# A change to a kernel

A Trainium2 kernel in raw Bass. Each change is traced through the code before it is run; then its result is given, and at the end why.

## The inputs

The reference program's inputs, by name, type and shape:

~~~text
x: float32 [32, 256, 256]
ctx_512: float32 [32, 120, 128]
L0_attn_x_r: float32 [256]
L0_attn_x_w: float32 [256]
L0_attn_x_k: float32 [256]
L0_attn_x_v: float32 [256]
L0_attn_x_a: float32 [256]
L0_attn_x_g: float32 [256]
L0_attn_k_k: float32 [256]
L0_attn_k_a: float32 [256]
L0_attn_r_k: float32 [16, 16]
L0_attn_W_r: float32 [256, 256]
L0_attn_W_k: float32 [256, 256]
L0_attn_W_v: float32 [256, 256]
L0_attn_W_o: float32 [256, 256]
L0_attn_w_lora_a: float32 [256, 64]
L0_attn_w_lora_b: float32 [64, 256]
L0_attn_w_lora_bias: float32 [256]
L0_attn_a_lora_a: float32 [256, 64]
L0_attn_a_lora_b: float32 [64, 256]
L0_attn_a_lora_bias: float32 [256]
L0_attn_g_lora_a: float32 [256, 128]
L0_attn_g_lora_b: float32 [128, 256]
L0_attn_g_lora_bias: float32 [256]
L0_attn_gn_weight: float32 [256]
L0_attn_gn_bias: float32 [256]
L0_xattn_Wq: float32 [256, 256]
L0_xattn_bq: float32 [256]
L0_xattn_Wk: float32 [128, 256]
L0_xattn_bk: float32 [256]
L0_xattn_Wv: float32 [128, 256]
L0_xattn_bv: float32 [256]
L0_xattn_Wo: float32 [256, 256]
L0_xattn_bo: float32 [256]
L0_ffn_moe_router: float32 [256, 8]
L0_ffn_moe_w13: float32 [8, 256, 1024]
L0_ffn_moe_w2: float32 [8, 512, 256]
~~~

## The kernel

This version passes the check below. Parts that the changes do not touch are left out, as marked.

~~~python
from contextlib import ExitStack
import concourse.bass as bass
from concourse import mybir
F32 = mybir.dt.float32
U32 = mybir.dt.uint32
I32 = mybir.dt.int32
ALU = mybir.AluOpType
ACT = mybir.ActivationFunctionType
AX = mybir.AxisListType
P = 128
B, T, C, H, D = 32, 256, 256, 16, 16
CC = C // P
TT = T // P
NT = B * TT
Q = P // B
HQ = H // Q
G = HQ * D
NC6 = 6
A_, B_, K_, V_, W_, R_ = range(NC6)
RL = 64
RG = 128
LKV, CD = 120, 128
NE, MD = 8, 512
SLOTT = 2 * B * T // P + NE
# ... lines 25 to 31 stand in the diff
def decoder_kernel(nc, d, out):
    ctx = ExitStack()
    with ctx:
        def dram(name, shape):
            return nc.dram_tensor(name, shape, F32, kind="Internal").ap()
        coef_d = dram("coef_d", (B, Q, T, NC6 * G))
        bg_d = dram("bg_d", (B * T, 2 * C))
        o_d = dram("o_d", (B, Q, T, G))
        xs_d = dram("xs_d", (NE * CAP + P, RW))
        x2_d = dram("x2_d", (B * T + P, C))
        def sb(name, shape, dt=F32):
            return ctx.enter_context(nc.sbuf_tensor(name, shape, dt))
        ident = sb("ident", [P, P])
        nident = sb("nident", [P, P])
        w13 = sb("w13", [P, NE * CC * 2 * MD])
        s_const = nc.alloc_semaphore("s_const")
        s_w13 = nc.alloc_semaphore("s_w13")
        zero = sb("zero", [P, RW])
        ids = sb("ids", [P, NT + 1], I32)
        constants(nc, ident, nident, zero, ids, x2_d, s_const)
        mark = nc.snapshot_sems()
        project(nc, d, ident, coef_d, bg_d)
        reuse_semaphores(nc, mark)
        scan(nc, d, ident, nident, coef_d, o_d, w13, s_w13)
        w2 = sb("w2", [P, NE * (MD // P), C])
        pair_experts = sb("pair_experts", [1, SLOTT // 2], I32)
        tile_rows = sb("tile_rows", [1, SLOTT], I32)
        s_w2 = nc.alloc_semaphore("s_w2")
        mark = nc.snapshot_sems()
        attend(nc, d, ident, zero, ids, o_d, bg_d, x2_d, xs_d, w2, s_w2, pair_experts, tile_rows)
        reuse_semaphores(nc, mark)
        experts(nc, ident, w13, w2, s_w13, s_w2, pair_experts, tile_rows, xs_d, x2_d)
# ... lines 64 to 67 left out
def constants(nc, ident, nident, zero, ids, x2_d, s_const):
    s_spare = nc.alloc_semaphore("s_spare")
    with nc.Block() as block:
        @block.gpsimd
        def _(pool):
            pool.memset(zero[:], 0.0).then_inc(s_const, 1)
            pool.memset(ident[:], 0.0).then_inc(s_const, 1)
            pool.wait_ge(s_const, 2)
            pool.affine_select(out=ident[:], in_=ident[:], compare_op=ALU.not_equal, fill=1.0, base=0,
# ... lines 77 to 89 left out
def project(nc, d, ident, coef_d, bg_d):
    ctx = ExitStack()
    with ctx:
        def sb(name, shape, dt=F32):
            return ctx.enter_context(nc.sbuf_tensor(name, shape, dt))
        def ps(name, shape):
            return ctx.enter_context(nc.psum_tensor(name, shape, F32))
        def sem(name):
            return nc.alloc_semaphore(name)
        MIX = ("r", "k", "v", "w", "a")
        w_rkv = sb("w_rkv", [P, 3, CC, C])
        w_lora = sb("w_lora", [P, 2, CC, 2 * RL])
        lora_raw = sb("lora_raw", [P, CC, 2 * RL])
        mix_w = sb("mix_w", [P, len(MIX), CC])
        omx = sb("omx", [P, len(MIX), CC])
        wa_b = sb("wa_b", [P, 2 * C])
        wr_t = sb("wr_t", [P, CC, C])
        ga = sb("ga", [P, CC, RG])
        w_rg = sb("w_rg", [P, CC, RG])
        g_b = sb("g_b", [P, C])
        bias_wa = sb("bias_wa", [P, 2, C])
        bias_g = sb("bias_g", [P, C])
        kk_row = sb("kk_row", [P, C])
        ka_row = sb("ka_row", [P, C])
        oma_row = sb("oma_row", [P, C])
        rk_row = sb("rk_row", [P, C])
        x_in = sb("x_in", [P, 2, TT, C])
        x_t = sb("x_t", [P, 2, CC, 1 + T])
        delta = sb("delta", [P, CC, T])
        mixed = sb("mixed", [P, 2, 3, CC, T])
        th = sb("th", [P, 2, T])
        sg = sb("sg", [P, 2, T])
        za = sb("za", [P, TT, 2 * C])
        wa = sb("wa", [P, 2, TT, 2 * C])
        kk0 = sb("kk0", [P, 2, TT, C])
        sq = sb("sq", [P, TT, C])
        ss = sb("ss", [P, TT, H])
        lss = sb("lss", [P, TT, H])
        inv = sb("inv", [P, TT, H])
        kk = sb("kk", [P, TT, C])
# ... lines 130 to 136 stand in the diff
        bs = sb("bs", [P, TT, H])
        coef = sb("coef", [P, 2, TT, Q, NC6, G])
        gate = sb("gate", [P, 2, TT, C])
        bonus = sb("bonus", [P, 2, TT, C])
        xt_p = ps("xt_p", [P, CC, T])
        l_p = ps("l_p", [P, 2, T])
        rv_p = ps("rv_p", [P, 2, C])
        kg_p = ps("kg_p", [P, 2, C])
        wa_p = ps("wa_p", [P, 2 * C])
        e12_p = [ps(f"e12_p{i}", [P, 2, C]) for i in range(TT)]
        ew_p = ps("ew_p", [P, TT, C])
        wld, wload = sem("p_wld"), sem("p_wload")
        zeroed, omx_ok, prep, wrt, wrt_ok, wrg, wrg_ok = (
            sem(n) for n in ("p_zeroed", "p_omx", "p_prep", "p_wrt", "p_wrt_ok", "p_wrg", "p_wrg_ok"))
        x_ld = [sem(f"p_x_ld{i}") for i in range(2)]
        stored = [sem(f"p_stored{i}") for i in range(2)]
        g_st = [sem(f"p_g_st{i}") for i in range(2)]
        bonus_st = [sem(f"p_bonus_st{i}") for i in range(2)]
        (xt, xt_ok, dlt, mix_ok, lora, th_ok, rv, g_m, wa_m, za_ok, kk0_ok, sq_ok, ss_ok, kk_ok,
         k_ok, g_ok, bs_ok, rv_ok, wa_ok, k_cp, u0_ok, u_ok, rr0_ok, rr_ok, b_ok, bonus_ok) = (
            sem("p_" + n) for n in (
                "xt", "xt_ok", "dlt", "mix_ok", "lora", "th_ok", "rv", "g_m", "wa_m", "za_ok", "kk0_ok",
                "sq_ok", "ss_ok", "kk_ok", "k_ok", "g_ok", "bs_ok", "rv_ok", "wa_ok", "k_cp",
                "u0_ok", "u_ok", "rr0_ok", "rr_ok", "b_ok", "bonus_ok"))
# ... lines 161 to 166 stand in the diff
            return v if len(v.shape) == 1 else v.rearrange("h d -> (h d)")
        def heads(ap):
            return ap.rearrange("p (h e) -> p h e", h=H)
        def over(ap):
            return ap.unsqueeze(2).broadcast_to([P, H, D])
        def hq(ap):
            return ap.rearrange("p (q g) -> p q g", q=Q)
        def wait(eng, sem_, value):
            if not (isinstance(value, int) and value <= 0):
                eng.wait_ge(sem_, value)
        def batches(eng, body):
            for b in range(2):
                body(b, b, 0, True, b >= 1, True, False)
            with eng.Fori(1, B // 2 - 1) as i:
                for s in range(2):
                    body(eng.snap(i * 2 + s), s, i, True, True, True, True)
            for b in range(B - 2, B + 2):
                body(b, b % 2, b // 2, b < B - 1, b <= B, b < B, True)
        with nc.Block() as block:
            @block.tensor
            def _(pe):
                pe.wait_ge(wload, 1)
                for m in range(CC):
                    for c in range(CC):
                        last = pe.transpose(xt_p[:, m, c * P:(c + 1) * P], w_rkv[:, 0, c, m * P:(m + 1) * P], ident[:])
                last.then_inc(wrt, 1)
                pe.wait_ge(wrt_ok, 1)
                for c in range(CC):
                    for m in range(CC):
                        last = pe.matmul(l_p[:, 0, c * RG:(c + 1) * RG], wr_t[:, m, c * P:(c + 1) * P], ga[:, m],
                                         start=m == 0, stop=m == CC - 1)
                last.then_inc(wrg, 1)
                pe.wait_ge(wrg_ok, 1)
                pe.wait_ge(prep, 1)
                def turn_x(b, s, k):
                    pe.wait_ge(x_ld[s], (k + 1) * 16)
                    wait(pe, mix_ok, b)
                    for t in range(TT):
                        for c in range(CC):
                            last = pe.transpose(xt_p[:, c, t * P:(t + 1) * P], x_in[:, s, t, c * P:(c + 1) * P], ident[:])
                    last.then_inc(xt, 1)
                def loras(b, s):
                    pe.wait_ge(xt_ok, b + 1)
                    wait(pe, th_ok, b * 2)
                    for sh in range(2):
                        for c in range(CC):
                            pe.matmul(l_p[:, 0], w_lora[:, sh, c], x_t[:, s, c, 1 - sh:1 - sh + T],
                                      start=sh == 0 and c == 0, stop=sh == 1 and c == CC - 1)
                    pe.wait_ge(mix_ok, b + 1)
                    for c in range(CC):
                        last = pe.matmul(l_p[:, 1], w_rg[:, c], mixed[:, s, 0, c], start=c == 0, stop=c == CC - 1)
                    last.then_inc(lora, 1)
                def decays(b):
# ... lines 220 to 231 stand in the diff
                def key_gate(b, s, t):
                    tok = slice(t * P, (t + 1) * P)
                    wait(pe, k_cp, b * TT + t)
                    for c in range(CC):
                        pe.matmul(kg_p[:, 0], mixed[:, s, 1, c, tok], w_rkv[:, 1, c], start=c == 0, stop=c == CC - 1)
                    pe.wait_ge(th_ok, b * 2 + 2)
                    pe.matmul(kg_p[:, 1], sg[:, s, tok], g_b[:], start=True, stop=True).then_inc(g_m, 1)
                def receptance_value(b, s, t):
                    tok = slice(t * P, (t + 1) * P)
                    wait(pe, rv_ok, b * TT + t)
                    for n, half in ((0, 0), (2, 1)):
                        for c in range(CC):
                            last = pe.matmul(rv_p[:, half], mixed[:, s, n, c, tok], w_rkv[:, n, c],
                                             start=c == 0, stop=c == CC - 1)
                    last.then_inc(rv, 1)
                def products(b, s, i, more, prev, cur, tail):
                    if more:
                        turn_x(b + 1, 1 - s, i + s)
                    if cur:
                        pe.wait_ge(th_ok, b * 2 + 1)
                        decay_gate(b, s, 0)
                        key_gate(b, s, 0)
                    if prev:
                        decays(b - 1)
                    if cur:
                        receptance_value(b, s, 0)
                        decay_gate(b, s, 1)
                        key_gate(b, s, 1)
                    if more:
                        loras(b + 1, 1 - s)
                    if cur:
                        receptance_value(b, s, 1)
                pe.wait_ge(cum_ok, CUMS)
                turn_x(0, 0, 0)
                loras(0, 0)
                batches(pe, products)
            @block.scalar
            def _(act):
                act.wait_ge(wrt, 1)
                act.copy(wr_t[:], xt_p[:]).then_inc(wrt_ok, 1)
                act.wait_ge(wrg, 1)
                act.copy(w_rg[:].rearrange("p c n -> p (c n)"), l_p[:, 0]).then_inc(wrg_ok, 1)
                act.wait_ge(zeroed, 2)
                def leave_x(b, s):
                    act.wait_ge(xt, b + 1)
                    wait(act, lora, b - 1)
                    wait(act, mix_ok, b - 1)
                    act.copy(x_t[:, s, :, 1:1 + T], xt_p[:]).then_inc(xt_ok, 1)
                def leave_loras(b, s):
                    act.wait_ge(lora, b + 1)
                    wait(act, wa_m, (b - 1) * TT)
                    act.activation(th[0:RL, s], l_p[0:RL, 0], ACT.Tanh)
                    act.copy(th[RL:P, s], l_p[RL:P, 0]).then_inc(th_ok, 1)
# ... lines 285 to 291 stand in the diff
                def norms(b):
                    act.wait_ge(ssc_ok, b + 1)
                    act.activation(lss[:], ss[:], ACT.Ln, scale=SS_UP).then_inc(lss_ok, 1)
                    act.wait_ge(lss_ok, b + 1)
                    wait(act, kk_ok, b * TT)
                    act.activation(inv[:], lss[:], ACT.Exp, scale=-0.5).then_inc(inv_ok, 1)
                def exps(b, s):
                    act.wait_ge(lcw, b + 1)
# ... lines 300 to 310 stand in the diff
                    act.copy(coef[:, s, t, :, K_], hq(kg_p[:, 0])).then_inc(k_cp, 1)
                    act.wait_ge(kk0_ok, n)
                    wait(act, ss_ok, n - TT)
                    act.activation(sq[:, t], kk0[:, s, t], ACT.Square).then_inc(sq_ok, 1)
                def leave_receptance_value(b, s, t):
                    act.wait_ge(rv, b * TT + t + 1)
                    act.wait_ge(bonus_ok, (b + 1) * TT)
                    act.copy(r_raw[:, s, t], rv_p[:, 0])
                    act.copy(coef[:, s, t, :, V_], hq(rv_p[:, 1])).then_inc(rv_ok, 1)
                def sigmoids(b, s):
                    wait(act, u0_ok, b * 4 - 6)
                    wait(act, ae_ok, (b - 1) * TT)
                    for t in range(TT):
                        act.wait_ge(za_ok, b * TT + t + 1)
                        act.activation(wa[:, s, t], za[:, t], ACT.Sigmoid).then_inc(wa_ok, 1)
                def rows(b, s, i, more, prev, cur, tail):
                    if prev:
                        logs(b - 1, 1 - s)
                        leave_receptance_value(b - 1, 1 - s, 1)
                        norms(b - 1)
                    if more:
                        leave_x(b + 1, 1 - s)
                    if cur:
                        act.wait_ge(stored[s], (i + 1) * 32)
                        wait(act, rr_ok, (b - 1) * TT)
                        leave_key(b, s, 0)
                    if prev:
# ... lines 338 to 348 left out
            def _(sp):
                for n, name in enumerate(("W_r", "W_k", "W_v")):
                    sp.dma_start(w_rkv[:, n], d["L0_attn_" + name].rearrange("(c p) n -> p c n", p=P)).then_inc(wld, 16)
                sp.dma_start(lora_raw[:, :, 0:RL], d["L0_attn_w_lora_a"].rearrange("(c p) n -> p c n", p=P)).then_inc(wld, 16)
                sp.dma_start(lora_raw[:, :, RL:], d["L0_attn_a_lora_a"].rearrange("(c p) n -> p c n", p=P)).then_inc(wld, 16)
                sp.dma_start(ga[:], d["L0_attn_g_lora_a"].rearrange("(c p) n -> p c n", p=P)).then_inc(wld, 16)
                sp.dma_start(g_b[:], d["L0_attn_g_lora_b"]).then_inc(wld, 16)
                for n, m in enumerate(MIX):
                    sp.dma_start(mix_w[:, n], vec("x_" + m).rearrange("(c p) -> p c", p=P), allow_slow_non_contiguous=True).then_inc(wld, 16)
# ... lines 358 to 376 left out
                def store_coef(b, s):
                    for t in range(TT):
                        n = b * TT + t + 1
                        sp.wait_ge(exp_ok, n)
# ... lines 381 to 383 left out
                        sp.wait_ge(k_ok, n)
                        sp.wait_ge(b_ok, n)
                        sp.dma_start(coef_d[bass.ds(b, 1), :, t * P:(t + 1) * P].rearrange("o q t f -> t (o q) f"),
                                     coef[:, s, t].rearrange("p q n g -> p q (n g)")).then_inc(stored[s], 16)
                def store(b, s, i, more, prev, cur, tail):
                    if not (isinstance(b, int) and b + 2 >= B):
                        load_x(b + 2, s)
                    if tail:
                        store_bonus(b - 2, s)
                    if cur:
                        store_gate(b, s)
                    if prev:
                        store_coef(b - 1, 1 - s)
                load_x(0, 0)
                load_x(1, 1)
                batches(sp, store)
                for s in range(2):
                    for done in (stored[s], g_st[s], bonus_st[s]):
                        sp.wait_ge(done, 32 * (B // 2 + 1))
            @block.vector
            def _(dve):
                dve.memset(wa_b[:], 0.0).then_inc(zeroed, 1)
                dve.memset(x_t[:, :, :, 0:1], 0.0).then_inc(zeroed, 1)
                for s in range(2):
                    dve.sem_inc(stored[s], 32)
                    dve.sem_inc(g_st[s], 32)
                    dve.sem_inc(bonus_st[s], 32)
                dve.wait_ge(wload, 1)
                dve.tensor_scalar(omx[:], mix_w[:], -1.0, 1.0, ALU.mult, ALU.add).then_inc(omx_ok, 1)
                dve.tensor_scalar(oma_row[:], ka_row[:], -1.0, 1.0, ALU.mult, ALU.add)
                dve.wait_ge(omx_ok, 1)
# ... lines 415 to 422 stand in the diff
                    dve.tensor_tensor(delta[:], x_t[:, s, :, 0:T], xt_p[:], ALU.subtract).then_inc(dlt, 1)
                    dve.wait_ge(dlt, b + 1)
                    wait(dve, rv, (b - 1) * TT)
                    for n in range(3):
                        for c in range(CC):
                            last = dve.scalar_tensor_tensor(mixed[:, s, n, c], delta[:, c], mix_w[:, n, c:c + 1],
                                                            xt_p[:, c], ALU.mult, ALU.add)
                    last.then_inc(mix_ok, 1)
                def unit_keys(b, s):
                    dve.wait_ge(inv_ok, b + 1)
                    wait(dve, b_ok, b * TT)
                    for t in range(TT):
                        dve.scalar_tensor_tensor(heads(kk[:, t]), heads(kk0[:, s, t]), SS_UP ** 0.5, over(inv[:, t]),
                                                 ALU.mult, ALU.mult).then_inc(kk_ok, 1)
                def rates(b, s):
                    dve.wait_ge(ei_ok, b * TT + TT)
                    for t in range(TT):
                        dve.tensor_tensor(ae[:, t], wa[:, s, t, C:2 * C], ew_p[:, t], ALU.mult).then_inc(ae_ok, 1)
                def receptances(b, s):
# ... lines 442 to 447 stand in the diff
                        dve.tensor_tensor(coef[:, s, t, :, A_], hq(kk[:, t]), hq(e12_p[t][:, 1]), ALU.mult).then_inc(a_ok, 1)
                def keys(b, s):
# ... lines 450 to 460 stand in the diff
                        dve.wait_ge(rr_ok, b * TT + t + 1)
                        dve.tensor_reduce(bs[:, t], heads(rr[:, t]), AX.X, ALU.add).then_inc(bs_ok, 1)
                def biased(b, t):
                    dve.wait_ge(wa_m, b * TT + t + 1)
                    wait(dve, wa_ok, b * TT + t + 1 - TT)
                    dve.tensor_tensor(za[:, t], wa_p[:], bias_wa[:].rearrange("p k c -> p (k c)"), ALU.add).then_inc(za_ok, 1)
                def key_gate(b, s, t):
                    dve.wait_ge(g_m, b * TT + t + 1)
                    wait(dve, sq_ok, (b - 1) * TT)
                    dve.tensor_tensor(kk0[:, s, t], kg_p[:, 0], kk_row[:], ALU.mult).then_inc(kk0_ok, 1)
                    dve.tensor_tensor(gate[:, s, t], kg_p[:, 1], bias_g[:], ALU.add).then_inc(g_ok, 1)
                def squares(b):
                    wait(dve, lss_ok, b)
                    for t in range(TT):
                        dve.wait_ge(sq_ok, b * TT + t + 1)
                        dve.tensor_reduce(ss[:, t], heads(sq[:, t]), AX.X, ALU.add).then_inc(ss_ok, 1)
                    dve.wait_ge(ss_ok, b * TT + TT)
                    dve.tensor_scalar(ss[:], ss[:], 1e-24, None, ALU.max).then_inc(ssc_ok, 1)
                def rows(b, s, i, more, prev, cur, tail):
                    if tail:
                        bonus_sums(b - 2)
                    if cur:
# ... lines 483 to 488 stand in the diff
                        dve.wait_ge(stored[1 - s], (i + s) * 32)
                        unit_keys(b - 1, 1 - s)
                        rates(b - 1, 1 - s)
                        receptances(b - 1, 1 - s)
                    if cur:
                        biased(b, 1)
                    if prev:
                        removals(b - 1, 1 - s)
                    if cur:
                        key_gate(b, s, 1)
                    if prev:
                        keys(b - 1, 1 - s)
                    if cur:
                        squares(b)
                mix(0, 0)
                batches(dve, rows)
            @block.gpsimd
            def _(pool):
                blocks = [[8, P // 8], [1, 8]]
                halves = [[8, P // 8], [0, 8]]
                def less(ap):
                    return [[-a, n] for a, n in ap]
                count = [0]
                def keep(dst, src, pattern, base, cm):
                    pool.affine_select(out=dst, in_=src, compare_op=ALU.is_ge, fill=0.0, base=base,
                                       pattern=pattern, channel_multiplier=cm).then_inc(cum_ok, 1)
                    count[0] += 1
                    pool.wait_ge(cum_ok, count[0])
                def set_to(dst, value):
# ... lines 518 to 524 stand in the diff
                    set_to(cum_m[:], 1.0)
                    keep(cum_m[:], cum_m[:], less(blocks), n - 1, 1)
                    keep(cum_m[:], cum_m[:], halves, 3, -1)
# ... lines 528 to 540 stand in the diff
                def bonuses(b, s, i):
                    pool.wait_ge(bonus_st[s], i * 32)
                    for t in range(TT):
                        pool.wait_ge(bs_ok, b * TT + t + 1)
                        pool.tensor_tensor(bonus[:, s, t].rearrange("p (q h e) -> p q h e", q=Q, h=HQ),
                                           coef[:, s, t, :, V_].rearrange("p q (h e) -> p q h e", h=HQ),
                                           bs[:, t].rearrange("p (q h) -> p q h", q=Q).unsqueeze(3).broadcast_to([P, Q, HQ, D]),
                                           ALU.mult).then_inc(bonus_ok, 1)
                def scaled(b, s):
                    n = [b * TT + t + 1 for t in range(TT)]
                    wait(pool, k_ok, b * TT)
                    for t in range(TT):
                        pool.wait_ge(wa_ok, n[t])
                        pool.tensor_tensor(u[:, t], wa[:, s, t, C:2 * C], ka_row[:], ALU.mult).then_inc(u0_ok, 1)
                    for t in range(TT):
                        pool.wait_ge(u0_ok, b * 4 + t + 1)
                        pool.tensor_tensor(u[:, t], u[:, t], oma_row[:], ALU.add).then_inc(u0_ok, 1)
                    for t in range(TT):
                        pool.wait_ge(kk_ok, n[t])
                        pool.wait_ge(ae_ok, n[t])
                        pool.tensor_tensor(coef[:, s, t, :, B_], hq(kk[:, t]), hq(ae[:, t]), ALU.mult).then_inc(b_ok, 1)
                    wait(pool, bs_ok, b * TT)
# ... lines 563 to 568 stand in the diff
                        pool.tensor_tensor(hq(rr[:, t]), hq(rr[:, t]), coef[:, s, t, :, K_], ALU.mult).then_inc(rr_ok, 1)
                def rows(b, s, i, more, prev, cur, tail):
                    if tail:
                        bonuses(b - 2, s, i)
                    if prev:
                        scaled(b - 1, 1 - s)
                pool.sem_inc(bonus_ok, 2 * TT)
                batches(pool, rows)
def scan(nc, d, ident, nident, coef_d, o_d, w13, s_w13):
    ctx = ExitStack()
    with ctx:
        def sb(name, shape, dt=F32):
            return ctx.enter_context(nc.sbuf_tensor(name, shape, dt))
        def sem(name):
            return nc.alloc_semaphore(name)
        def both(name):
            return [sem(f"c_{name}{h}") for h in range(2)]
        NBK = T // TB
        IH = D // 2
        GH = HQ * IH
        W = GH * D
        RING = 2 * TB
        coef = sb("sc_coef", [P, RING * NC6, G])
        x = sb("sc_x", [P, 2, 2, W])
        z = sb("sc_z", [P, 2, W])
        kept = sb("sc_kept", [P, 2, W])
# ... lines 595 to 601 left out
        a_ok, prod_ok, u_ok, kept_ok, z_ok, x0_ok, x_ok, s_ok = (both(n) for n in "a prod u kept z x0 x s".split())
        prep_ok, o_m, o_ok = sem("c_prep"), sem("c_o_m"), sem("c_o")
# ... lines 604 to 622 left out
        with nc.Block() as block:
            @block.sync
            def _(sp):
                def load(row, s):
                    sp.dma_start(coef[:, s * TB * NC6:(s + 1) * TB * NC6].rearrange("p (t n) g -> p t (n g)", t=TB),
# ... lines 628 to 641 left out
            def _(pool):
                def outer_kv(r, h):
                    ins = pool.tensor_tensor(wide(x[:, r % 2, h]),
                                             by_i(coef[:, slot(r, V_)].rearrange("p (h f i) -> p h f i", h=HQ, f=2)[:, :, h]),
                                             by_j(coef[:, slot(r, K_)]), ALU.mult)
                    return ins
                def prepare(s):
                    n = s * TB
                    scaled = coef[:, slot(n, A_):slot(n, W_) + 1:W_ - A_]
                    pool.tensor_tensor(scaled, scaled, coef[:, slot(n - 1, W_)].unsqueeze(1).broadcast_to([P, 2, G]),
                                       ALU.mult).then_inc(prep_ok, 1)
                def steps(i, first, last):
                    for s in range(2):
                        for k in range(TB):
# ... lines 656 to 658 left out
                            for h in range(2):
                                if not (first and r == 0):
                                    pool.wait_ge(u_ok[h], t)
                                    pool.tensor_tensor(wide(z[:, h]), by_i(ou[:, U_AT, :, h]), by_j(coef[:, slot(r, B_)]),
# ... lines 663 to 673 left out
            def _(dve):
                def red(dst, src):
                    return dve.tensor_reduce(dst, src, AX.X, ALU.add)
                def read(r, h):
                    at_r = coef[:, slot(r, R_)].rearrange("p (h j) -> p j h", h=HQ).unsqueeze(3).broadcast_to([P, D, HQ, IH])
                    return dve.tensor_tensor(r_prod[:, r // TB, :, r % TB // 2, h].rearrange("p j (h i) -> p j h i", h=HQ),
                                             state[h][:].rearrange("p (h i j) -> p j h i", h=HQ, i=IH), at_r, ALU.mult)
                def steps(i, first, last):
                    for s in range(2):
                        for k in range(TB):
# ... lines 684 to 687 left out
                            before = (r - 1) % RING
                            summed = before % 2 == 1
# ... lines 690 to 695 left out
                            for h in range(2):
                                dve.wait_ge(s_ok[h], t)
                                if summed:
                                    dve.tensor_tensor(wide(prod[:, h, 1]), wide(state[h][:]), by_j(coef[:, slot(r, A_)]),
                                                      ALU.mult).then_inc(a_ok[h], 1)
                                    dve.wait_ge(a_ok[h], at(dve, i * TB + r // 2))
                                    red(ou[:, U_AT, :, h], prod[:, h, 1].rearrange("p (h i j) -> p h i j", h=HQ, j=D)).then_inc(u_ok[h], 1)
                                    read(before, h).then_inc(prod_ok[h], 1)
                                else:
                                    two = coef[:, slot(before, R_):slot(r, A_) + 1].rearrange("p n g -> p (n g)")
# ... lines 706 to 708 left out
                                    red(ou[:, before:U_AT + 1:U_AT - before, :, h],
                                        prod[:, h].rearrange("p k (g j) -> p k g j", j=D)).then_inc(u_ok[h], 1)
                                if k == 0:
                                    dve.tensor_tensor(wide(kept[:, h]), wide(state[h][:]), by_j(coef[:, slot(r, W_)]),
# ... lines 713 to 718 left out
            def _(pe):
                def add(h, src, start=False, weights=ident):
                    return pe.matmul(state[h][:], weights[:], src, start=start, stop=True, skip_group_check=True)
                def sum_r(s, js):
                    for j in js:
                        last = pe.matmul(o_p[s][:, 0:TB // 2 * G], ident[:], r_prod[:, s, j].rearrange("p n f g -> p (n f g)"),
# ... lines 725 to 758 left out
            def _(act):
                def leave(n, s, i, fresh):
# ... lines 761 to 768 left out
                    act.wait_ge(u_ok[1], at(act, n * TB + TB - 1))
# ... lines 770 to 779 left out
def attend(nc, d, ident, zero, ids, o_d, bg_d, x2_d, xs_d, w2, s_w2, pair_experts, tile_rows):
    ctx = ExitStack()
    with ctx:
        def sb(name, shape, dt=F32):
            return ctx.enter_context(nc.sbuf_tensor(name, shape, dt))
# ... lines 785 to 840 left out
        before, ones = sb("m_before", [P, P]), sb("m_ones", [P, P])
# ... lines 842 to 846 left out
        eq, cand, rest, both = sb("m_eq", GE), sb("m_cand", GE), sb("m_rest", GE), sb("m_both", GE)
# ... lines 848 to 875 left out
        names = ("wld zeroed own wload consts ld_o ld_bg ld_x ld_ctx x2_st mu oc sq ss lv rs zz z1 z2 z3 z zt zt_ok y y1 bn1 mv1 lv1 "
                 "rstd1 x1 x1b x1t x1t_ok q q_ok ctx ctx_ok kv k_ok v_ok k_own sc mx sub ex pt pt_ok pv lden rden at y2 y2_ok "
                 "bn2 mv2 lv2 rstd2 x2 x2t x2t_ok lg lg_ok passed")
        S = {n: nc.alloc_semaphore("a_" + n) for n in names.split()}
# ... lines 880 to 884 left out
        def wait(eng, name, value):
            if not (isinstance(value, int) and value <= 0):
                eng.wait_ge(S[name], value)
# ... lines 888 to 912 left out
        with nc.Block() as block:
            @block.sync
            def _(sp):
                for dst, src in loads:
                    sp.dma_start(dst, src, allow_slow_non_contiguous=True).then_inc(S["wld"], 16)
# ... lines 918 to 954 left out
            def _(pe):
                pe.wait_ge(S["wload"], 1)
                pe.wait_ge(S["consts"], 2)
                def turn(dst, src):
                    for t in range(TT):
                        for c in range(CC):
                            last = pe.transpose(dst[:, c * T + t * P:c * T + (t + 1) * P], src[:, t, c * P:(c + 1) * P], ident[:])
                    return last
                def times(dst, src_t, w, cols):
                    for t in range(TT):
                        for c in range(CC):
                            last = pe.matmul(dst[:, t * cols:(t + 1) * cols], src_t[:, c, t * P:(t + 1) * P], w[:, c],
# ... lines 967 to 979 left out
                def turn_probs(b, t, gs):
                    for g in gs:
# ... lines 982 to 985 left out
                        for h in range(HB):
                            last = pe.transpose(pt_p[g % 2][0:LKV, h], pr[:, t, g // 2, (g % 2) * HB + h], ident[:])
# ... lines 988 to 1013 left out
                def ranks(k):
                    cols = c_p[:, GT * NE:2 * GT * NE]
                    pe.wait_ge(chosen, (k + 1) * CHOSEN)
                    pe.matmul(cols, before[:], both[:].rearrange("p n e -> p (n e)"), start=True, stop=False)
                    return pe.matmul(cols, ones[:], seen[:, 0:GT].rearrange("p n e -> p (n e)"), start=False, stop=True)
                def round_(j, par, i, g, a, b, c, r, m):
# ... lines 1020 to 1043 left out
                    if a:
# ... lines 1045 to 1048 left out
                        pe.transpose(c_p[:, 0:LKV], ctx_in[:], ident[0:LKV, 0:LKV]).then_inc(S["ctx"], 1)
# ... lines 1050 to 1062 left out
                    if c:
                        wait(pe, "at", j - 2)
                        if a:
                            wait(pe, "k_ok", j)
# ... lines 1067 to 1084 left out
            def _(act):
# ... lines 1086 to 1088 left out
                def weigh(k):
                    act.wait_ge(gap_ok, k + 1)
                    act.activation(ex[:], gap[:], ACT.Exp).then_inc(ex_ok, 1)
# ... lines 1092 to 1097 left out
                def exp(b, t, f):
                    wait(act, "sub", b * NU + t * CC + f + 1)
                    act.activation(pr[:, t, f], pr[:, t, f], ACT.Exp).then_inc(S["ex"], 1)
                def inverse_root(dst, mid, src, mid_s, done, value, scale):
                    act.activation(mid, src, ACT.Ln, bias=eps[:], scale=scale).then_inc(S[mid_s], 1)
                    wait(act, mid_s, value)
                    act.activation(dst, mid, ACT.Exp, scale=-0.5).then_inc(S[done], 1)
                def round_(j, par, i, g, a, b, c, r, m):
# ... lines 1106 to 1134 left out
                    if c:
# ... lines 1136 to 1139 left out
                        act.activation(rden_t[:], rden_t[:], ACT.Exp, scale=-1.0).then_inc(S["rden"], 1)
# ... lines 1141 to 1170 left out
            def _(dve):
# ... lines 1172 to 1186 left out
                def choose_first(k):
# ... lines 1188 to 1193 left out
                    then(2, dve.tensor_reduce(top[:, 0], logits[:], AX.X, ALU.max))
                    then(3, dve.tensor_tensor(eq[:], logits[:], per_tile(top[:, 0]), ALU.is_equal))
                    then(4, dve.scalar_tensor_tensor(cand[:], eq[:], -float(NE), per_expert(e8_row[:]), ALU.mult, ALU.add))
                    then(5, dve.tensor_reduce(idx[:, 0], cand[:], AX.X, ALU.min))
                    then(6, dve.tensor_tensor(mask[:, :, 0], per_expert(e_row[:]), per_tile(idx[:, 0]), ALU.is_equal))
                    then(7, dve.scalar_tensor_tensor(rest[:], mask[:, :, 0], -3e38, logits[:], ALU.mult, ALU.add))
                def choose_second(k):
# ... lines 1201 to 1204 left out
                    then(8, dve.tensor_reduce(top[:, 1], rest[:], AX.X, ALU.max))
                    dve.tensor_tensor(gap[:], top[:, 1], top[:, 0], ALU.subtract).then_inc(gap_ok, 1)
                    then(9, dve.tensor_tensor(eq[:], rest[:], per_tile(top[:, 1]), ALU.is_equal))
                    then(10, dve.scalar_tensor_tensor(cand[:], eq[:], -float(NE), per_expert(e8_row[:]), ALU.mult, ALU.add))
                    then(11, dve.tensor_reduce(idx[:, 1], cand[:], AX.X, ALU.min))
# ... lines 1210 to 1213 left out
                def list_rows(k):
# ... lines 1215 to 1221 left out
                    then(2, dve.tensor_reduce(slot_f[:], own_rank[:], AX.X, ALU.add))
# ... lines 1223 to 1239 left out
                def normalise(n, dst, src, rstd_s, done, value):
                    bn6, mv, lv_, rstd = norms[n]
                    wait(dve, rstd_s, value)
                    for t in range(TT):
                        last = dve.tensor_scalar(dst[:, t], src[:, t], mv[:, t, 0:1], rstd[:, t], ALU.subtract, ALU.mult)
                    last.then_inc(S[done], 1)
                def shift(b, u):
# ... lines 1247 to 1251 left out
                    dve.tensor_reduce(m, view, AX.X, ALU.max).then_inc(S["mx"], 1)
# ... lines 1253 to 1255 left out
                    dve.tensor_tensor(pr[:, t, f].rearrange("p (e h) k -> p e h k", e=2), view,
                                      m.unsqueeze(3).broadcast_to([P, 2, HB, LKV]), ALU.subtract).then_inc(S["sub"], 1)
                def round_(j, par, i, g, a, b, c, r, m):
                    if g:
                        src = o_in[:].rearrange("p t q (h e) -> p (t q h) e", e=D)
                        wait(dve, "ld_o", (j + 1) * (16 * TT))
                        dve.tensor_reduce(mu[:], src, AX.X, ALU.add).then_inc(S["mu"], 1)
# ... lines 1263 to 1276 left out
                    if g:
                        wait(dve, "sq", j + 1)
                        dve.tensor_reduce(ss[:], heads(sq[:]), AX.X, ALU.add).then_inc(S["ss"], 1)
# ... lines 1280 to 1289 left out
                    if a:
# ... lines 1291 to 1294 left out
                        last.then_inc(S["k_ok"], 1)
# ... lines 1296 to 1337 left out
                then(dve.tensor_tensor(cnt[:], rank[0:1, GT], first_row[0:1], ALU.subtract))
# ... lines 1339 to 1350 left out
                then(dve.tensor_reduce(te[:], past[:], AX.X, ALU.add))
                then(dve.tensor_tensor(past_rows[:], past[:], skip[:].unsqueeze(1).broadcast_to(wide), ALU.mult))
                then(dve.tensor_reduce(row_f[:], past_rows[:], AX.X, ALU.add))
# ... lines 1354 to 1365 left out
            def _(pool):
# ... lines 1367 to 1369 left out
                pool.memset(before[:], 1.0).then_inc(S["own"], 1)
                pool.wait_ge(S["own"], 1)
                pool.affine_select(out=before[:], in_=before[:], compare_op=ALU.is_gt, fill=0.0, base=0,
# ... lines 1373 to 1396 left out
                def round_(j, par, i, g, a, b, c, r, m):
# ... lines 1398 to 1401 left out
                    if a:
                        wait(pool, "k_ok", j)
# ... lines 1404 to 1426 left out
def experts(nc, ident, w13, w2, s_w13, s_w2, pair_experts, tile_rows, xs_d, x2_d):
    ctx = ExitStack()
    with ctx:
        def sb(name, shape, dt=F32):
            return ctx.enter_context(nc.sbuf_tensor(name, shape, dt))
        def ps(name, shape):
            return ctx.enter_context(nc.psum_tensor(name, shape, F32))
        def sem(name):
            return nc.alloc_semaphore(name)
# ... lines 1436 to 1448 left out
        ld = [sem(f"e_ld{i}") for i in range(2)]
        to_ld = [sem(f"e_to_ld{i}") for i in range(MR)]
        xt, xt_ok, gate_m, up_m, silu_ok, h_ok, ht, ht_ok, y_m, y_ok, added, passed = (
            sem("e_" + n) for n in "xt xt_ok gate_m up_m silu_ok h_ok ht ht_ok y_m y_ok added passed".split())
        def wait(eng, sem_, value):
            if not (isinstance(value, int) and value <= 0):
                eng.wait_ge(sem_, value)
        def tiles(eng, body, experts_of=lambda i: None):
            def pair(q, half, before, after):
# ... lines 1458 to 1460 left out
                for s in range(2):
                    body(j[s], s, i, before or s == 1, after or s == 0, e, q, half * 2 + s)
# ... lines 1463 to 1470 left out
        with nc.Block() as block:
            @block.sync
            def _(sp):
                def load(j, s, i, before, after, e, q, m):
# ... lines 1475 to 1481 left out
            def _(pe):
# ... lines 1483 to 1489 left out
                def turn_x(j, s, k):
                    pe.wait_ge(ld[s], (k + 1) * 16)
                    wait(pe, xt_ok, j)
                    for c in range(CC):
                        last = pe.transpose(xt_p[:, c * P:(c + 1) * P], x[:, s, c * P:(c + 1) * P], ident[:])
# ... lines 1495 to 1500 left out
                def turn_hidden(j, s):
                    wait(pe, h_ok, j + 1)
                    wait(pe, ht_ok, j)
                    for m in range(MC):
                        last = pe.transpose(ht_p[:, m], h[:, s, m * P:(m + 1) * P], ident[:])
# ... lines 1506 to 1513 left out
                def tile(j, s, i, before, after, e, q, m):
# ... lines 1515 to 1517 left out
                    if before:
# ... lines 1519 to 1522 left out
                    if before:
# ... lines 1524 to 1529 left out
            def _(act):
                def leave(j, s, q, m):
# ... lines 1532 to 1534 left out
                    act.activation(y[:, s], y_p[s][:, 0:C], ACT.Identity, scale=to[:, m, 1:2].bitcast(F32)).then_inc(y_ok, 1)
                def tile(j, s, i, before, after, e, q, m):
# ... lines 1537 to 1539 left out
                    if before:
# ... lines 1541 to 1544 left out
            def _(pool):
                def add(j, s, i, before, after, e, q, m):
# ... lines 1547 to 1555 left out
            def _(dve):
# ... lines 1557 to 1564 left out
                def tile(j, s, i, before, after, e, q, m):
                    if before:
# ... lines 1567 to 1575 left out
def finish(nc, x2_d, out):
    ctx = ExitStack()
    with ctx:
        def sb(name, shape, dt=F32):
            return ctx.enter_context(nc.sbuf_tensor(name, shape, dt))
        def sem(name):
            return nc.alloc_semaphore(name)
        RING, GRP = 4, 4
# ... lines 1584 to 1590 left out
        ld = [sem(f"f_ld{i}") for i in range(RING)]
        stored = [sem(f"f_stored{i}") for i in range(RING)]
        eps_ok, bn_ok, mv_ok, lv_ok, rstd_ok, res_ok, passed = (sem("f_" + n) for n in "eps bn mv lv rstd res passed".split())
# ... lines 1594 to 1596 left out
        with nc.Block() as block:
# ... lines 1598 to 1604 left out
            def _(dve):
# ... lines 1606 to 1617 left out
                def normalise(g):
# ... lines 1619 to 1622 left out
                    for n in range(GRP):
                        last = dve.tensor_scalar(res[:, r, n], x2[:, r, n], mv[:, r, n, 0:1], rstd[:, r, n], ALU.subtract, ALU.mult)
# ... lines 1625 to 1631 left out
            def _(act):
# ... lines 1633 to 1637 left out
                for g in range(NG):
# ... lines 1639 to 1642 left out
                    act.activation(rstd[:, r], lv[:, r], ACT.Exp, scale=-0.5).then_inc(rstd_ok, 1)
# ... lines 1644 to 1672 left out
~~~

## The check

Each version is built for the chip and then run in the instruction-level simulator with its race detector on. The run must end, and the outputs must be finite and agree with the reference within bounds. A version can fail by a data race, a semaphore race, a deadlock, NaN or inf, wrong values, a read of memory that it has not written, or a refusal by the build. The simulator fills memory that was never written with NaN and refuses most reads of bytes that still belong to an earlier tile. The race detector takes semaphore waits and drains, with what follows from them, as order. Queue order serves between TensorE's matmuls and transposes, except in the row-tile case below; on another engine it does not order a compute instruction's write after an earlier compute instruction's read, whatever the distance. It also counts as data races, when nothing orders them, two engines on one PSUM bank and 32-partition quadrant, reads included; two matmuls from different row tiles of one tiling mode into one bank and quadrant; and two Pool instructions in which different Q7 cores both read or both write the same 16 partitions, the cores being counted from each operand's start partition. A wait on an engine's compute instruction covers its earlier compute instructions. Most reads of SBUF or PSUM bytes last written under another tensor's name are refused, padding included.

## Change 1, to the kernel above

~~~diff
--- before.py
+++ after.py
@@ -25,7 +25,7 @@
 TB = 8
 EPS = 1e-5
 EXP_HALF = 0.6065306597126334
-CUMS = 21
+CUMS = 13
 RW = C + 2
 CAP = B * T + P
 GT = 2 * TT
@@ -130,7 +130,8 @@
         r_raw = sb("r_raw", [P, 2, TT, C])
         lw = sb("lw", [P, TT, C])
         ae = sb("ae", [P, TT, C])
-        cum = [sb(f"cum{i}", [P, P]) for i in range(3)]
+        cum = [sb(f"cum{i}", [P, P]) for i in range(2)]
+        later = sb("later", [P, 1])
         cum_m = sb("cum_m", [P, P])
         u = sb("u", [P, TT, C])
         rr = sb("rr", [P, TT, C])
@@ -161,6 +162,7 @@
         cum_ok, lw_ok, lc, exp_ok, ae_ok, r_ok, a_ok, ssc_ok, lss_ok, inv_ok = (
             sem("p_" + n) for n in ("cum_ok", "lw_ok", "lc", "exp_ok", "ae_ok", "r_ok", "a_ok", "ssc_ok", "lss_ok", "inv_ok"))
         w_ok, ei_ok, lcw = sem("p_w_ok"), sem("p_ei_ok"), sem("p_lcw")
+        e2_ok, first_ok = sem("p_e2_ok"), sem("p_first")
         SS_UP = 2.0 ** 20
         def vec(name):
             v = d["L0_attn_" + name]
@@ -220,12 +222,10 @@
                     wait(pe, u_ok, b * TT)
                     for t in range(TT):
                         pe.wait_ge(lw_ok, b * TT + t + 1)
-                        last = pe.matmul(ew_p[:, t], cum[2][:], lw[:, t], start=True, stop=True)
+                        last = pe.matmul(ew_p[:, t], cum[1][:], lw[:, t], start=True, stop=True)
                     last.then_inc(lcw, 1)
                     for t in range(TT):
-                        for n in range(2):
-                            last = pe.matmul(e12_p[t][:, n], cum[n][:], lw[:, t], start=True, stop=True)
-                        last.then_inc(lc, 1)
+                        pe.matmul(e12_p[t][:, 0], cum[0][:], lw[:, t], start=True, stop=True).then_inc(lc, 1)
                 def decay_gate(b, s, t):
                     wait(pe, za_ok, b * TT + t)
                     pe.matmul(wa_p[:], th[:, s, t * P:(t + 1) * P], wa_b[:], start=True, stop=True).then_inc(wa_m, 1)
@@ -285,7 +285,7 @@
                     act.activation(sg[:, s], l_p[:, 1], ACT.Sigmoid).then_inc(th_ok, 1)
                 def logs(b, s):
                     act.preload_act_table_set("natural_log_exp_and_others")
-                    wait(act, lc, b * TT)
+                    wait(act, e2_ok, b * TT)
                     for t in range(TT):
                         act.wait_ge(wa_ok, b * TT + t + 1)
                         act.activation(lw[:, t], wa[:, s, t, 0:C], ACT.Ln, scale=EXP_HALF).then_inc(lw_ok, 1)
@@ -300,11 +300,12 @@
                     for t in range(TT):
                         act.activation(coef[:, s, t, :, W_], hq(ew_p[:, t]), ACT.Exp).then_inc(w_ok, 1)
                     for t in range(TT):
-                        act.wait_ge(lc, b * TT + t + 1)
+                        act.wait_ge(e2_ok, b * TT + t + 1)
                         act.wait_ge(w_ok, b * TT + t + 1)
                         act.activation(ew_p[:, t], e12_p[t][:, 0], ACT.Exp, scale=-1.0).then_inc(ei_ok, 1)
                         act.wait_ge(ei_ok, b * TT + t + 1)
-                        act.activation(e12_p[t][:], e12_p[t][:], ACT.Exp).then_inc(exp_ok, 1)
+                        act.activation(e12_p[t][:, 0], e12_p[t][:, 0], ACT.Exp)
+                        act.activation(e12_p[t][:, 1], e12_p[t][:, 1], ACT.Exp, scale=later[:, 0:1]).then_inc(exp_ok, 1)
                 def leave_key(b, s, t):
                     n = b * TT + t + 1
                     act.wait_ge(g_ok, n)
@@ -415,8 +416,10 @@
                 for c in range(CC):
                     for n, col in ((3, slice(0, RL)), (4, slice(RL, 2 * RL))):
                         dve.tensor_scalar(w_lora[:, 0, c, col], lora_raw[:, c, col], omx[:, n, c:c + 1], None, ALU.mult)
-                        last = dve.tensor_scalar(w_lora[:, 1, c, col], lora_raw[:, c, col], mix_w[:, n, c:c + 1], None, ALU.mult)
-                last.then_inc(prep, 1)
+                        dve.tensor_scalar(w_lora[:, 1, c, col], lora_raw[:, c, col], mix_w[:, n, c:c + 1], None, ALU.mult)
+                dve.tensor_reduce(later[:], ident[:].rearrange("p (n k) -> p n k", k=8)[:, :, 0], AX.X, ALU.add).then_inc(first_ok, 1)
+                dve.wait_ge(first_ok, 1)
+                dve.tensor_scalar(later[:], later[:], -1.0, 1.0, ALU.mult, ALU.add).then_inc(prep, 1)
                 def mix(b, s):
                     dve.wait_ge(xt_ok, b + 1)
                     wait(dve, mix_ok, b)
@@ -442,6 +445,10 @@
                     for t in range(TT):
                         dve.wait_ge(exp_ok, b * TT + t + 1)
                         dve.tensor_tensor(coef[:, s, t, :, R_], hq(r_raw[:, s, t]), hq(e12_p[t][:, 0]), ALU.mult).then_inc(r_ok, 1)
+                def before(b):
+                    for t in range(TT):
+                        dve.wait_ge(lc, b * TT + t + 1)
+                        dve.tensor_tensor(e12_p[t][:, 1], e12_p[t][:, 0], lw[:, t], ALU.subtract).then_inc(e2_ok, 1)
                 def removals(b, s):
                     for t in range(TT):
                         dve.wait_ge(kk_ok, b * TT + t + 1)
@@ -450,11 +457,6 @@
                     for t in range(TT):
                         dve.wait_ge(u0_ok, b * 4 + t + 3)
                         dve.tensor_tensor(u[:, t], u[:, t], ew_p[:, t], ALU.mult).then_inc(u_ok, 1)
-                    for t in range(TT):
-                        n = b * TT + t + 1
-                        dve.wait_ge(u_ok, n)
-                        dve.wait_ge(k_cp, n)
-                        dve.tensor_tensor(coef[:, s, t, :, K_], coef[:, s, t, :, K_], hq(u[:, t]), ALU.mult).then_inc(k_ok, 1)
                 def bonus_sums(b):
                     dve.wait_ge(bonus_ok, (b + 2) * TT)
                     for t in range(TT):
@@ -483,6 +485,8 @@
                         biased(b, 0)
                         dve.wait_ge(g_st[s], (i + 1) * 32)
                         key_gate(b, s, 0)
+                    if prev:
+                        before(b - 1)
                     if more:
                         mix(b + 1, 1 - s)
                     if prev:
@@ -518,7 +522,7 @@
                     pool.memset(dst, value).then_inc(cum_ok, 1)
                     count[0] += 1
                     pool.wait_ge(cum_ok, count[0])
-                for n in range(2):
+                for n in range(1):
                     set_to(cum[n][:], 1.0)
                     keep(cum[n][:], cum[n][:], blocks, -n, -1)
                     keep(cum[n][:], cum[n][:], less(halves), -4, 1)
@@ -528,13 +532,12 @@
                     pool.tensor_tensor(cum[n][:], cum[n][:], cum_m[:], ALU.subtract).then_inc(cum_ok, 1)
                     count[0] += 1
                     pool.wait_ge(cum_ok, count[0])
-                set_to(cum[1][:].rearrange("p (n k) -> p n k", k=8)[:, :, 0:1], 0.0)
-                set_to(cum[2][:], 0.0)
+                set_to(cum[1][:], 0.0)
                 set_to(cum_m[:], 1.0)
                 keep(cum_m[:], cum_m[:], less(halves), 0, 1)
                 keep(cum_m[:], cum_m[:], halves, 7, -1)
                 for k, dst, base, cm, pattern in ((0, 0, 3, -1, [[8, P // 8]]), (7, 7, -4, 1, [[-8, P // 8]])):
-                    keep(cum[2][:].rearrange("p (n k) -> p n k", k=8)[:, :, dst],
+                    keep(cum[1][:].rearrange("p (n k) -> p n k", k=8)[:, :, dst],
                          cum_m[:].rearrange("p (n k) -> p n k", k=8)[:, :, k], pattern, base, cm)
                 assert count[0] == CUMS
                 pool.wait_ge(prep, 1)
@@ -563,6 +566,10 @@
                     for t in range(TT):
                         pool.wait_ge(r_ok, n[t])
                         pool.tensor_tensor(hq(rr[:, t]), coef[:, s, t, :, R_], hq(rk_row[:]), ALU.mult).then_inc(rr0_ok, 1)
+                    for t in range(TT):
+                        pool.wait_ge(u_ok, n[t])
+                        pool.wait_ge(k_cp, n[t])
+                        pool.tensor_tensor(coef[:, s, t, :, K_], coef[:, s, t, :, K_], hq(u[:, t]), ALU.mult).then_inc(k_ok, 1)
                     for t in range(TT):
                         pool.wait_ge(rr0_ok, n[t])
                         pool.wait_ge(k_ok, n[t])
~~~

### Trace

1. Hunks in order.
   - `CUMS` goes 21 to 13. `cum` has two tensors, and `later` [P,1] is new. `e2_ok` and `first_ok` are new.
   - PE `decays` uses `cum[1]` for `ew_p` and writes only `e12_p[t][:, 0]`, one `lc` per t.
   - ACT `logs` waits `e2_ok`. `exps` waits `e2_ok` and splits the exponential, the second half with `scale=later[:, 0:1]`.
   - DVE setup builds `later` and moves `prep` onto it. New `before(b)` writes `e12_p[t][:, 1]`. `keys` loses the K_ product. `rows` calls `before(b - 1)` ahead of `mix`.
   - Pool builds one cumulative matrix plus the `cum[1]` totals and takes the K_ product with `k_ok`.

2. Constants count. The loop with n=0 gives set, keep, keep, set, keep, keep, subtract, which is 7. Then come set `cum[1]`, set `cum_m`, two keeps and two more keeps: 7+2+2+2 = 13. This equals `CUMS`, so the assert and PE's `wait_ge(cum_ok, CUMS)` agree.

3. Is the subtraction the old second matrix? For old n the positive part keeps p <= col-n and p >= 8N+4. The negative part keeps p >= col-n+1 and p <= 8N+3. Row col therefore gives the sum over 8N..col-n less the sum over 8N..8N+3. Going from n=0 to n=1 removes exactly lw[col]. At k=0, n=1 gave the negative half sum, still n=0 less lw, and the old code then zeroed that column. The columns of the stationary operand become output partitions, so the zeroing concerns partitions p%8==0.

4. Does `later` reproduce that zero? `ident` columns 0,8,...,120 summed over X give 1 on p%8==0 and 0 elsewhere. `-1*x+1` gives 0 there and 1 elsewhere. Partition 0: exp(0*v)=1. Partition 5: exp(v). Partition 8: 1. The old values return, given finite v, and v is a finite fp32 sum of logs that already fed exponentials.

5. Who orders `later`? The reduce reads `ident`, written in `constants` in an earlier Block. PE reads `ident` after the same `wload` wait, but what a Block's end orders is in no printed line. The reduce increments `first_ok`, DVE waits 1, and the in-place scalar op follows. ACT first reads `later` after `e2_ok` 1, a DVE increment later in DVE order, and such a wait covers earlier DVE instructions. `prep` now sits after the w_lora writes and `oma_row`, so its PE and Pool waiters still cover them.

6. Operands. `before` has one PSUM input (`e12_p`) and one SBUF input (`lw`), fp32 output in PSUM, all [P,256]. This respects the PSUM page of the Trainium skill, which allows one PSUM tensor input on VectorE. The Pool product uses coef, u and coef, all SBUF, so PSUM is not touched. The ACT scale is a [P,1] SBUF pointer, a form the ScalarE page gives. `tensor_reduce` takes [P,16] to [P,1]. SBUF changes by minus one 512-byte row plus a small tensor.

7. Banks. `e12_p[t]` is 2*256*4 = 2048 bytes, one bank each. At b=0: PE writes bank t=0, lc=1; DVE `before` t=0 runs while PE writes bank t=1, a different bank. DVE t=1 waits lc 2. ACT enters bank 0 only after `e2_ok` 1, bank 1 after 2. DVE returns through `receptances` after `exp_ok`, which is on the second of the two activations and covers the first. On `ew_p`, ACT starts after `lcw`, and `rates` waits `ei_ok` b*2+2, so ACT has left that bank. No pair meets.

8. Reuse of `e12_p` at batch b. PE waits `u_ok` b*2. In DVE order `keys(b-1)` follows `receptances` and `removals` of b-1, so their reads are covered, and the ACT exponentials through `exp_ok`. DVE's new write of `[:, 1]` follows its own old `removals` read; queue order alone would not serve, but `wait_ge(lc, b*TT+t+1)` leads through PE's `u_ok` wait to completion of that read. ACT's in-place write of `[:, 0]` after its own inverse read is ordered by `ei_ok`.

9. `lw` reuse. Readers are now PE and DVE. ACT `logs(b)` waits `e2_ok` b*2, all of `before(b-1)`, each of which waited on `lc`. The `ew_p` matmuls precede `lc` on PE. For b=1 this is 2, for b=31 it is 62; both counts are reached by earlier rows.

10. `k_ok` moves from DVE to Pool. Pool waits `u_ok` n and `k_cp` n, so it sees DVE's `u` and ACT's K_. The next `u` write waits `k_ok` b*2, now Pool's own completion, which also implies `u_ok`. The rr product waits `k_ok` n. ACT overwrites K_ slot s after `rr_ok` (b-1)*2, covering b-2, and after `stored[s]`. SP lines 381 to 383 are unseen. Could SP lose an A_ or R_ edge formerly carried by DVE's `k_ok`? Pool's `k_ok` n follows `u_ok` n, a DVE increment after both `receptances` and `removals`, so the coverage survives.

11. Edges lost with DVE's `k_cp` wait. `key_gate` has its own `sq_ok`, `g_m` and `g_st` waits; kk0's own old reads are covered by `kk_ok` waits in `removals`. `kk` rewritten in `unit_keys(b)` after `removals(b-1)` is covered through `before(b)` and PE's `u_ok`. `ae` is guarded by `b_ok`. Nothing printed leaned on `k_cp` alone.

12. Cycles. In row b, DVE `before(b-1)` precedes `mix(b+1)`. It needs PE `decays(b-1)`, reached after `turn_x(b+1)` (`mix_ok` b, from row b-1), `decay_gate(b,0)` (`za_ok` b*2) and `key_gate(b,0)` (`k_cp` b*2, `th_ok`). PE `decays` needs `u_ok` (b-1)*2 from row b-1 and `lw_ok` from ACT's first item in row b. That needs `e2_ok` (b-1)*2, from row b-1. None needs `mix(b+1)`; `loras(b+1)` comes after `decays` on PE, and ACT's `leave_x` comes after `logs`.

13. Pool at the end of row b waits `u_ok` for b-1. DVE `keys(b-1)` waits `u0_ok` b'*4+t+3 with b'=b-1, issued earlier in the same Pool body. Before it, DVE waits `g_m` for (b,1). PE gets there after `k_cp` for (b,0). ACT `leave_key(b,0)` needs `stored` and `rr_ok` for b-2, Pool's previous row. `receptance_value(b,0)` needs `rv_ok` b*2, gated by `bonus_ok` b*2, which with the initial 4 means bonuses to b-3, also the previous row. The loop is open. At b=32 `before(31)` runs with `prev`; at 33 only tail work remains. ACT lines 338 to 348 are unseen and not judged.

14. Semaphores: `e2_ok` is DVE only, `lc` PE only, `k_ok` Pool only, all rising, so no wait is met by mixed producers.

15. Weighing: arithmetic, counts, banks and reuse all close. The riskiest access is DVE's write of `e12_p[t][:, 1]` in a bank PE has just written and ACT will read; `dve.wait_ge(lc, b * TT + t + 1)` and `act.wait_ge(e2_ok, b * TT + t + 1)` close it. The remaining risk lies in unseen ACT lines and the reach of `ident`'s ordering. The forecast is a pass.

Verdict before the run: it passes the check (chance of passing: 88 in 100).

### Result

The version passed the check. It also gave the right result on a Trainium2 chip.

## Why change 1 passed

A near version failed with a data race:

~~~text
PsumBankConflict: PSUM bank conflict (core 0): DVE READ(e12_p1) and the earlier Activation WRITE(e12_p1) both use PSUM bank 6, partitions 0-31, and nothing orders them: the earlier instruction is Activation instruction #35 and engine DVE is only synchronized with Activation instructions through #34.
Prior Instruction I-494 : ACT Activation out=[dt.float32@e12_p1_set+256:[[512, 128], [1, 256]]] in=[dt.float32@e12_p1_set+256:[[512, 128], [1, 256]], 0, dt.float32@later_set:[[1, 128], [1, 1]], 0] func=ActivationFunctionType.Exp  update:S[p_exp2_ok]++1
[cut]
~~~

From that version to this one:

~~~diff
--- before.py
+++ after.py
@@ -163,5 +163,5 @@
             sem("p_" + n) for n in ("cum_ok", "lw_ok", "lc", "exp_ok", "ae_ok", "r_ok", "a_ok", "ssc_ok", "lss_ok", "inv_ok"))
         w_ok, ei_ok, lcw = sem("p_w_ok"), sem("p_ei_ok"), sem("p_lcw")
-        e2_ok, exp2_ok, first_ok = sem("p_e2_ok"), sem("p_exp2_ok"), sem("p_first")
+        e2_ok, first_ok = sem("p_e2_ok"), sem("p_first")
         SS_UP = 2.0 ** 20
         def vec(name):
@@ -305,6 +305,6 @@
                         act.activation(ew_p[:, t], e12_p[t][:, 0], ACT.Exp, scale=-1.0).then_inc(ei_ok, 1)
                         act.wait_ge(ei_ok, b * TT + t + 1)
-                        act.activation(e12_p[t][:, 0], e12_p[t][:, 0], ACT.Exp).then_inc(exp_ok, 1)
-                        act.activation(e12_p[t][:, 1], e12_p[t][:, 1], ACT.Exp, scale=later[:, 0:1]).then_inc(exp2_ok, 1)
+                        act.activation(e12_p[t][:, 0], e12_p[t][:, 0], ACT.Exp)
+                        act.activation(e12_p[t][:, 1], e12_p[t][:, 1], ACT.Exp, scale=later[:, 0:1]).then_inc(exp_ok, 1)
                 def leave_key(b, s, t):
                     n = b * TT + t + 1
@@ -452,5 +452,4 @@
                 def removals(b, s):
                     for t in range(TT):
-                        dve.wait_ge(exp2_ok, b * TT + t + 1)
                         dve.wait_ge(kk_ok, b * TT + t + 1)
                         dve.tensor_tensor(coef[:, s, t, :, A_], hq(kk[:, t]), hq(e12_p[t][:, 1]), ALU.mult).then_inc(a_ok, 1)
~~~

The split exponential was the easiest place to break. In `exps`, ACT rewrites `e12_p[t][:, 0]` and then `e12_p[t][:, 1]`. Both halves make up one 2 KiB bank, and DVE's `receptances` reads half 0 behind `exp_ok`. This version puts `.then_inc(exp_ok, 1)` on the second activation. A wait on an engine's compute instruction covers its earlier compute instructions, so `dve.wait_ge(exp_ok, b * TT + t + 1)` holds DVE back until both halves are written.

The near version had `exp_ok` on the first activation and `exp2_ok` on the second. `receptances` could then read half 0 while ACT wrote half 1. The message names that write: output offset +256, scale `later`, `update:S[p_exp2_ok]`. It is ACT #35, while DVE was ordered only through #34, likely the half-0 exponential. The printed code also explains why `e12_p1` is named: `rates` has already waited `ei_ok` to b*2+2, an increment after the t=0 pair, so only t=1 was exposed.

The deciding rule is in the check's text and on the Trainium skill's PSUM page: two engines conflict per bank and 32-partition quadrant, even at disjoint columns. The kernel before the change wrote both halves with one activation carrying `exp_ok`. The new `before` writes are fenced by `lc` and `e2_ok`.

The trace in hindsight. Step 7 decided it: it saw that `exp_ok` is "on the second of the two activations and covers the first", in the same bank. That is the real reason, although step 15 ranked the `before` write as riskier.

Step 12 is false in "`turn_x(b+1)` (`mix_ok` b, from row b-1)". The call passes b+1 into `wait(pe, mix_ok, b)`, so the value is b+1. `mix(b)` in row b-1 supplies it, so the conclusion stands.

Step 5 left open what a Block's end orders for `ident`. Steps 10 and 13 noted unseen SP and ACT lines. The simulator pass settles these for the check, and the chip run shows a right result there.

To carry over. When one PSUM activation is split into two over the same bank, check that the waits of a reader on another engine cover the last of them, as by a semaphore on it or on a later compute instruction of the same engine, even if that reader touches only the first half's columns.
